# A change to a kernel

A Trainium2 kernel in Tile for eight cores. Each change is traced through the code before it is run; then its result is given, and at the end why.

## The inputs

From the reference program:

~~~python
kernel_name = 'mk_seq_preln_d2_jaxref_r8_026ea9'
~~~

The reference program's inputs, by name, type and shape, before any split over the cores:

~~~text
L0_attn_x: bfloat16 [2, 1024, 128]
L0_attn_W_Q: bfloat16 [16, 64, 128]
L0_attn_b_Q: bfloat16 [16, 64]
L0_attn_W_K: bfloat16 [16, 64, 128]
L0_attn_b_K: bfloat16 [16, 64]
L0_attn_W_V: bfloat16 [16, 64, 128]
L0_attn_b_V: bfloat16 [16, 64]
L0_attn_W_O: bfloat16 [16, 128, 64]
L0_attn_b_O: bfloat16 [128]
L0_ffn_wg_red: bfloat16 [16, 128]
L0_ffn_wg: bfloat16 [8, 16]
L0_ffn_w1: bfloat16 [8, 128, 512]
L0_ffn_b1: bfloat16 [8, 512]
L0_ffn_w2: bfloat16 [8, 512, 128]
L0_ffn_b2: bfloat16 [8, 128]
L1_attn_fc1_w: bfloat16 [128, 128]
L1_attn_fc1_b: bfloat16 [128]
L1_attn_in_proj_w: bfloat16 [512, 128]
L1_attn_conv_w: bfloat16 [256, 4]
L1_attn_conv_b: bfloat16 [256]
L1_attn_x_proj_w: bfloat16 [40, 256]
L1_attn_dt_proj_w: bfloat16 [256, 8]
L1_attn_dt_proj_b: bfloat16 [256]
L1_attn_A_log: bfloat16 [256, 16]
L1_attn_D: bfloat16 [256]
L1_attn_out_proj_w: bfloat16 [128, 256]
L1_attn_fc2_w: bfloat16 [128, 128]
L1_attn_fc2_b: bfloat16 [128]
L1_ffn_gate_w: bfloat16 [8, 128]
L1_ffn_gate_b: bfloat16 [8]
L1_ffn_rms_w: bfloat16 [8]
L1_ffn_w1: bfloat16 [8, 128, 256]
L1_ffn_b1: bfloat16 [8, 256]
L1_ffn_w2: bfloat16 [8, 256, 128]
L1_ffn_b2: bfloat16 [8, 128]
~~~

## The kernel

This version passes the check below. Parts that the changes do not touch are left out, as marked.

~~~python
import ml_dtypes
import numpy as np
import concourse.bass as bass
from concourse import mybir
BF = mybir.dt.bfloat16
F32 = mybir.dt.float32
I32 = mybir.dt.int32
AF = mybir.ActivationFunctionType
ALU = mybir.AluOpType
AX = mybir.AxisListType
ET = mybir.EngineType
G8 = [list(range(8))]
# ... lines 13 to 23 left out
def _consts():
    bf = ml_dtypes.bfloat16
    ident = np.eye(128, dtype=np.float32)
# ... lines 27 to 35 left out
    blk = np.zeros((4, 512), np.float32)
    for j in range(4):
        blk[j, j * 128 : j * 128 + 128] = 1.0
    return dict(
        ident=ident.astype(bf), identf=ident, sel=sel2.astype(bf), red=red.astype(bf),
        hmask=np.repeat(np.eye(4, dtype=np.float32), 32, 0).astype(bf),
        ineg=ineg.astype(bf), blk=blk.astype(bf),
    )
def kernel(tc, ins, outs):
    nc = tc.nc
    V, S, P, T, SP = nc.vector, nc.scalar, nc.gpsimd, nc.tensor, nc.sync
    I = {k.replace("L0_", "a_").replace("L1_", "b_"): v[(slice(None),) * len(v.shape)] for k, v in ins.items()}
    cst = {k: nc.inline_tensor(v, name="k_" + k) for k, v in _consts().items()}
    with (
        tc.sbuf_pool(name="w", bufs=1) as W,
        tc.sbuf_pool(name="wk", bufs=2) as K,
        tc.psum_pool(name="ps", bufs=2) as PS,
# ... lines 53 to 55 left out
    ):
        def big(name="big", dt=F32):
            return PS.tile([128, 1024], dt, tag="big", bufs=2, name=name)
        def acc(name="acc"):
            return PS.tile([128, 512], F32, tag="acc", bufs=1, name=name)
        def sm(name="sm", dt=F32):
            return PS.tile([128, 512 if dt == F32 else 1024], dt, tag="sm", bufs=3, name=name)
        def wt(shape, dt, name):
            return W.tile(shape, dt, name=name)
        ones = wt([128, 128], BF, "ones")
        V.memset(ones[:], 1.0)
        def warm(n, kind=None):
            wp = (kind or sm)("warm")
            for _ in range(n):
                T.matmul(wp[:, 0:512].rearrange("p (a b) -> p a b", a=4), lhsT=ones[:], rhs=ones[:].unsqueeze(1).to_broadcast([128, 4, 128]), start=True, stop=True)
        apid = S.partition_id()
        xb = wt([128, 2, 128], BF, "xb")
        for i in range(2):
            own = S.snap((apid % 4) * 256 + i * 128)
            S.dma_start(out=xb[:, i, :], in_=I["a_attn_x"][0, bass.ds(own, 128), :])
        xs_ = [wt([128, 2, 128], BF, f"xs{j}") for j in range(4)]
        def load_x(j):
            SP.dma_start(out=xs_[j][:], in_=I["a_attn_x"][0, j * 256 : j * 256 + 256, :].rearrange("(p i) d -> p i d", p=128))
# ... lines 79 to 81 left out
        SP.dma_start(out=wk[:], in_=I["a_attn_W_K"].rearrange("(a h) (k two) d -> (h k) a (two d)", a=4, two=2))
        SP.dma_start(out=wq[:], in_=I["a_attn_W_Q"].rearrange("(a h) (k two) d -> (h k) a (two d)", a=4, two=2))
        ident = wt([128, 128], BF, "ident")
        SP.dma_start(out=ident[:], in_=cst["ident"][:, :])
        load_x(1)
        S.preload_act_table_set("natural_log_exp_and_others")
        bq = wt([4, 128, 2], BF, "bq")
        P.dma_start(out=bq[:], in_=I["a_attn_b_Q"].rearrange("(a h) (k two) -> a (h k) two", a=4, two=2))
        wv = wt([128, 8, 128], BF, "wv")
        SP.dma_start(out=wv[:], in_=I["a_attn_W_V"].rearrange("h k d -> (h k) d").rearrange("(p a) d -> p a d", a=8))
# ... lines 92 to 97 left out
        SP.dma_start(out=identf[:], in_=cst["identf"][:, :])
        wo = wt([128, 16, 64], BF, "wo")
        SP.dma_start(out=wo[:], in_=I["a_attn_W_O"].rearrange("h d k -> d h k"))
        bv = wt([8, 128], BF, "bv")
        SP.dma_start(out=bv[:], in_=I["a_attn_b_V"].rearrange("(a h) k -> a (h k)", h=2))
        bo = wt([1, 128], BF, "bo")
        SP.dma_start(out=bo[:], in_=I["a_attn_b_O"].unsqueeze(0))
        wgr = wt([16, 128], BF, "wgr")
        SP.dma_start(out=wgr[:], in_=I["a_ffn_wg_red"][:, :])
        wg = wt([8, 16], BF, "wg")
        SP.dma_start(out=wg[:], in_=I["a_ffn_wg"][:, :])
        blk = wt([128, 512], BF, "blk")
        b1r = wt([128, 4, 128], BF, "b1r")
        c1r = wt([128, 2, 128], BF, "c1r")
        for t in (blk, b1r, c1r):
            V.memset(t[:], 0.0)
        b1v = I["a_ffn_b1"].rearrange("e h -> (e h)").rearrange("(a o j p) -> o j a p", a=4, o=2, j=4)
        c1v = I["b_ffn_b1"].rearrange("e h -> (e h)").rearrange("(a o j p) -> o j a p", a=2, o=2, j=4)
        for o in range(2):
            SP.dma_start(out=blk[64 * o : 64 * o + 4, :], in_=cst["blk"][:, :])
            SP.dma_start(out=b1r[64 * o : 64 * o + 4], in_=b1v[o])
        b2 = wt([8, 128], BF, "b2")
        SP.dma_start(out=b2[:], in_=I["a_ffn_b2"][:, :])
        w1 = [wt([128, 2, 512], BF, f"w1_{e}") for e in range(4)]
        w2 = [wt([128, 8, 128], BF, f"w2_{e}") for e in range(4)]
        for e in range(4):
            SP.dma_start(out=w1[e][:], in_=I["a_ffn_w1"][2 * e : 2 * e + 2].rearrange("e d h -> d e h"))
            SP.dma_start(out=w2[e][:], in_=I["a_ffn_w2"][2 * e : 2 * e + 2].rearrange("e (t p) d -> p (e t) d", p=128))
# ... lines 126 to 131 left out
        for j in range(4):
            o = SP.snap(((pid + j) % 4) * 64)
            rows = slice((j % 2) * 64, (j % 2) * 64 + 64)
            cols = slice(j * 64, j * 64 + 64)
            SP.dma_start(out=inpx[rows, j // 2, :], in_=I["b_attn_in_proj_w"][bass.ds(o, 64), :])
            SP.dma_start(out=cwb[:, cols, :], in_=I["b_attn_conv_w"][bass.ds(o, 64), :].unsqueeze(0).to_broadcast([128, 64, 4]))
            SP.dma_start(out=cw5[0:4, cols], in_=I["b_attn_conv_w"][bass.ds(o, 64), :].rearrange("c w -> w c"))
            SP.dma_start(out=convb[:, cols], in_=I["b_attn_conv_b"][bass.ds(o, 64)].unsqueeze(0))
            SP.dma_start(out=xpw[:, 64 + j * 64 : 128 + j * 64], in_=I["b_attn_x_proj_w"][:, bass.ds(o, 64)])
            if j == 3:
                SP.dma_start(out=xpw[:, 0:64], in_=I["b_attn_x_proj_w"][:, bass.ds(o, 64)])
        inpz = wt([64, 128], BF, "inpz")
        oz = SP.snap((pid % 4) * 64 + 256)
        SP.dma_start(out=inpz[:], in_=I["b_attn_in_proj_w"][bass.ds(oz, 64), :])
        fc1 = wt([128, 128], BF, "fc1")
        SP.dma_start(out=fc1[:], in_=I["b_attn_fc1_w"][:, :])
        fc1b = wt([128, 1], BF, "fc1b")
# ... lines 149 to 156 stand in the diff
            SP.dma_start(out=alog[64 * n : 64 * n + 64, :], in_=I["b_attn_A_log"][:, :])
            SP.dma_start(out=dD16[64 * n : 64 * n + 64, :], in_=I["b_attn_D"].unsqueeze(1))
        sel = wt([128, 8, 128], BF, "sel")
        SP.dma_start(out=sel[:], in_=cst["sel"][:, :].rearrange("p (k f) -> p k f", k=8))
        ineg = wt([5, 4], BF, "ineg")
        SP.dma_start(out=ineg[:], in_=cst["ineg"][:, :])
        red = wt([128, 8, 64], BF, "red")
        SP.dma_start(out=red[:], in_=cst["red"][:, :].rearrange("p (k f) -> p k f", k=8))
        outp = wt([128, 256], BF, "outp")
        SP.dma_start(out=outp[:], in_=I["b_attn_out_proj_w"][:, :])
        fc2 = wt([128, 128], BF, "fc2")
        SP.dma_start(out=fc2[:], in_=I["b_attn_fc2_w"][:, :])
        fc2b = wt([1, 128], BF, "fc2b")
        SP.dma_start(out=fc2b[:], in_=I["b_attn_fc2_b"].unsqueeze(0))
        gw = wt([8, 128], BF, "gw")
        SP.dma_start(out=gw[:], in_=I["b_ffn_gate_w"][:, :])
        gb = wt([1, 8], BF, "gb")
        SP.dma_start(out=gb[:], in_=I["b_ffn_gate_b"].unsqueeze(0))
        rw16 = wt([1, 8], BF, "rw16")
        SP.dma_start(out=rw16[:], in_=I["b_ffn_rms_w"].unsqueeze(0))
        for o in range(2):
            SP.dma_start(out=c1r[64 * o : 64 * o + 4], in_=c1v[o])
        c2 = wt([8, 128], BF, "c2")
        SP.dma_start(out=c2[:], in_=I["b_ffn_b2"][:, :])
        v1w = wt([128, 8, 256], BF, "v1w")
        SP.dma_start(out=v1w[:], in_=I["b_ffn_w1"].rearrange("e d h -> d e h"))
        v2w = wt([128, 16, 128], BF, "v2w")
        SP.dma_start(out=v2w[:], in_=I["b_ffn_w2"].rearrange("e (t p) d -> p (e t) d", p=128))
        eps = wt([128, 1], F32, "eps")
# ... lines 186 to 193 stand in the diff
        V.memset(f1b5[:], 0.0)
        e4 = wt([1, 5], BF, "e4")
        V.memset(e4[:], 0.0)
        V.memset(e4[:, 4:5], 1.0)
        yz = wt([64, 2, 1024], BF, "yz")
        P.memset(yz[:], 0.0)
        mhalf = wt([128, 2], F32, "mhalf")
        P.memset(mhalf[:], -0.5)
        vpid = V.partition_id()
        vb = V.snap(vpid // 4)
        tpid = T.partition_id()
        tb = T.snap(tpid // 4)
        eidx = wt([128, 8], F32, "eidx")
        for e in range(8):
            P.memset(eidx[:, e : e + 1], float(8 - e))
        def stats(src, n, name):
            st = K.tile([128, n, 6], F32, name=name + "st", tag=f"lnst{n}")
            mv = K.tile([128, n, 2], F32, name=name + "mv", tag=f"lnmv{n}", bufs=4)
# ... lines 212 to 216 left out
        def rstd_act(mv, n, name):
            rs = K.tile([128, n], F32, name=name + "rs", tag=f"lnrs{n}", bufs=4)
            S.activation(out=rs[:], in_=mv[:, :, 1], func=AF.Ln, bias=eps[:])
            S.activation(out=rs[:], in_=rs[:], func=AF.Exp, scale=-0.5)
            return rs
        def rstd(v, n, name, e=1e-5):
            rs = K.tile([128, n], F32, name=name + "rp", tag=f"lnrp{n}", bufs=4)
# ... lines 224 to 226 left out
        def run(*lists):
            lists = [list(x) for x in lists]
            while any(lists):
                for x in lists:
                    if x:
                        x.pop(0)()
# ... lines 233 to 238 left out
        def make_m():
            mps = [big("mp"), big("mp")]
            for a in range(4):
                for two in range(2):
                    for h in range(4):
# ... lines 244 to 246 left out
                        T.matmul(mps[h // 2][:, o : o + 128], lhsT=wq[r, a, c], rhs=wk[r, a, c], start=(two == 0), stop=(two == 1),
                                 tile_position=(32 * h, 0), skip_group_check=True)
            return mps
        def evac_m(mps, a0, a1):
            for g in range(2):
                S.copy(M[:].rearrange("p (a h) d -> p h a d", h=4)[:, 2 * g : 2 * g + 2, a0:a1],
# ... lines 253 to 255 left out
        class Ln1:
# ... lines 257 to 277 left out
            def tr(self, i=None):
                self.tp = sm("tp", BF)
                for k in range(2) if i is None else (i,):
                    T.transpose(self.tp[:, k * 128 : k * 128 + 128], self.xn[:, k, :], ident[:])
            def copy(self, eng, i=None):
                c = slice(0, 256) if i is None else slice(i * 128, i * 128 + 128)
                (S.copy if eng is S else V.tensor_copy)(self.dst[:, c], self.tp[:, c])
        Yall = wt([128, 32, 128], BF, "Yall")
        def make_y(i):
# ... lines 287 to 290 left out
            V.tensor_add(Yall[:, 4 * i : 4 * i + 4, :], yp[:].rearrange("p (h q) -> p h q", h=4), cb[:, 4 * hq : 4 * hq + 4].unsqueeze(2).to_broadcast([128, 4, 128]))
# ... lines 292 to 301 left out
        warm(5)
# ... lines 303 to 312 left out
        for two in range(2):
            T.transpose(bp[:, two * 4 : two * 4 + 4], bq[:, :, two], ident[0:4, 0:4])
# ... lines 315 to 318 left out
        V.tensor_tensor(out=bqb[:], in0=bqT[:].unsqueeze(3).to_broadcast([128, 2, 4, 4]), in1=hmask[:].unsqueeze(1).unsqueeze(1).to_broadcast([128, 2, 4, 4]), op=ALU.mult)
        xn1[0].copy(V)
        wp = acc("wvp")
        wp = wp[:].bitcast(BF)
        for a in range(8):
            T.transpose(wp[:, a * 128 : a * 128 + 128], wv[:, a, :], ident[:])
# ... lines 325 to 336 left out
        warm(3)
        S.copy(wvT[:].rearrange("d (p a) -> d a p", a=8), wp.rearrange("d (a p) -> d a p", a=8))
# ... lines 339 to 343 left out
        flg = wt([1, 1], I32, "flg")
        fs = wt([128, 32], F32, "fs")
        msq = []
        def flag_a():
            for a in range(2):
                m = K.tile([128, 8, 128], F32, name="msq", tag="dA", bufs=4)
                P.tensor_mul(m[:], M[:, 8 * a : 8 * a + 8, :], M[:, 8 * a : 8 * a + 8, :])
                msq.append(m)
        def flag_b(a):
            V.reduce_sum(fs[:, 4 * a : 4 * a + 4], msq[a // 2][:, 4 * (a % 2) : 4 * (a % 2) + 4, :], axis=AX.X)
        def flag_c():
            V.tensor_scalar_mul(fs[:, 0:16], fs[:, 0:16], 1.0 / M_LIM)
            V.scalar_tensor_tensor(out=fs[:, 16:32], in0=cb[:], scalar=1.0 / C_LIM, in1=cb[:], op0=ALU.mult, op1=ALU.mult)
        def flag_d():
            fp = sm("fp")
# ... lines 359 to 365 stand in the diff
        def prep_wo(i):
            wp = sm("wop", BF)
            for a in range(4):
                T.transpose(wp[:, a * 128 : a * 128 + 128], wo[:, 8 * i + 2 * a : 8 * i + 2 * a + 2, :].rearrange("p h k -> p (h k)"), ident[:])
            if i == 0:
                T.transpose(wp[:, 512:520], bv[:], ident[0:8, 0:8])
            V.tensor_copy(woT[:, 4 * i : 4 * i + 4].rearrange("p a d -> p (a d)"), wp[:, 0:512])
            if i == 0:
                V.tensor_copy(bvT[:], wp[:, 512:520])
        ccol = wt([128, 1], BF, "ccol")
        def prep_crow_a():
            cp = sm("cp")
            for a in range(8):
                T.matmul(cp[:, 0:1], lhsT=woT[:, a, :], rhs=bvT[:, a : a + 1], start=(a == 0), stop=(a == 7))
            V.tensor_copy(ccol[:], cp[:, 0:1])
        def prep_crow_b():
            cp = sm("cpr")
            T.matmul(cp[0:1, 0:128], lhsT=ccol[:], rhs=ident[:], start=True, stop=False)
            T.matmul(cp[0:1, 0:128], lhsT=ones[0:1, 0:1], rhs=bo[:], start=False, stop=True)
# ... lines 385 to 417 left out
        def prep_conv_a():
            V.tensor_copy(f1b5[:, 0:4], fc1b[:].to_broadcast([128, 4]))
            mp = sm("inpT", BF)
            for ct in range(2):
                T.transpose(mp[:, ct * 128 : ct * 128 + 128], inpx[:, ct, :], ident[:])
            T.transpose(mp[:, 256:320], inpz[:], ident[0:64, 0:64])
            V.tensor_copy(inpT[:], mp[:, 0:256])
            V.tensor_copy(zT[:], mp[:, 256:320])
        def prep_conv_b():
            mp = sm("WxTp")
            T.matmul(mp[:, 0:256], lhsT=fc1[:], rhs=inpT[:], start=True, stop=True)
            T.matmul(mp[:, 256:320], lhsT=fc1[:], rhs=zT[:], start=True, stop=True)
            for n in range(2):
                T.matmul(mp[64 * n : 64 * n + 64, 320:321], lhsT=zT[:], rhs=fc1b[:], start=True, stop=True)
            V.tensor_copy(Wx0[:], mp[:, 0:256])
            V.tensor_copy(WzT[:], mp[:, 256:320])
            V.tensor_copy(bz[:], mp[:, 320:321])
        def prep_conv_c():
            cv = cwb[:].rearrange("p c w -> p w c")
            V.tensor_mul(WxT[:, :, 64:320], Wx0[:].unsqueeze(1).to_broadcast([128, 4, 256]), cv)
            V.tensor_copy(WxT[:, :, 0:64], WxT[:, :, 256:320])
# ... lines 439 to 443 left out
        def prep_conv_d(mp):
            V.tensor_mul(biasL[:, 64:320], mp[0:5, 0:256], cw5[:])
            V.tensor_mul(biasL[:, 0:64], mp[0:5, 192:256], cw5[:, 192:256])
        def prep_conv_e():
            mp = sm("bTp")
            for n in range(2):
                for ct in range(2):
                    c0 = (64 if n == 0 else 0) + ct * 128
                    T.matmul(mp[:, 2 * n + ct : 2 * n + ct + 1], lhsT=biasL[0:5, c0 : c0 + 128], rhs=ineg[:, 3:4], start=True, stop=True)
            V.tensor_copy(biasT[:], mp[:, 0:4])
# ... lines 454 to 460 left out
        def prep_xp():
            mp = sm("xpT", BF)
            for v in range(4):
                T.transpose(mp[:, v * 40 : v * 40 + 40], xpw[:, vcol(v) : vcol(v) + 128], ident[0:40, 0:40])
            V.tensor_copy(xpTs[:].rearrange("p a b -> p (a b)"), mp[:, 0:160])
            mp = sm("dtwTp", BF)
            T.transpose(mp[0:8, 0:64], dtw[:], ident[0:64, 0:64])
            V.tensor_copy(dtwT[:], mp[0:8, 0:64])
        def prep_bc():
            for v in range(4):
                P.tensor_copy(Bl[:, v], xpTs[:, v, 8:24].unsqueeze(1).to_broadcast([128, 8, 16]))
                P.tensor_copy(Cl[:, v], xpTs[:, v, 24:40].unsqueeze(1).to_broadcast([128, 8, 16]))
# ... lines 473 to 480 left out
        def prep_A():
            S.activation(out=Aex[:], in_=alog[:], func=AF.Exp)
            dD = wt([128, 1], F32, "dD")
            P.tensor_copy(dD[:], dD16[:])
            for n in range(2):
                r = slice(64 * n, 64 * n + 64)
                P.tensor_scalar_mul(diagD[r, :], ident[r, 64 * n : 64 * n + 64], dD[r, :])
            P.tensor_scalar_mul(Aex[:], Aex[:], -1.0)
            P.tensor_mul(Asel[:].rearrange("p k (c n) -> p (k c) n", n=16), sel[:].rearrange("p k (c n) -> p (k c) n", n=16),
                         Aex[:].unsqueeze(1).to_broadcast([128, 64, 16]))
# ... lines 491 to 495 left out
        def prep_out_a():
            mp = sm("fc2T", BF)
            T.transpose(mp[:, 0:128], fc2[:], ident[:])
            T.transpose(mp[:, 128:136], gw[:], ident[0:8, 0:8])
# ... lines 500 to 502 left out
            T.matmul(mp[:, 0:8], lhsT=ones[0:1, :], rhs=rw16[:], start=True, stop=True)
            T.matmul(mp[0:1, 128:256], lhsT=ones[0:8, 0:1], rhs=c2[:], start=True, stop=True)
# ... lines 505 to 515 left out
        x2Tb = [wt([128, 128], BF, f"x2Tb{i}") for i in range(2)]
# ... lines 517 to 521 left out
        def norm_quad(i, op, width=4):
            rc = K.tile([128, 4, 1], F32, name="rc", tag="rc")
            ov = op[:, 0:260].rearrange("p (h k) -> p h k", h=4)
            V.reciprocal(rc[:], ov[:, :, 64:65])
            V.tensor_mul(Ob[i][:], ov[:, :, 0:64], rc[:].to_broadcast([128, 4, 64]))
        def ot_quad(i):
            qh, hq = i // 4, i % 4
            tp = sm("otp", BF)
            for a in range(2):
                T.transpose(tp[:, a * 128 : a * 128 + 128], Ob[i][:, 2 * a : 2 * a + 2, :].rearrange("p h k -> p (h k)"), ident[:])
            V.tensor_copy(OT[:, 2 * hq : 2 * hq + 2, qh * 128 : qh * 128 + 128], tp[:, 0:256].rearrange("p (a q) -> p a q", a=2))
        def chain_a0(qh, ap_=None):
            ap_ = ap_ or sm("ap_")
            for hp in range(6):
                T.matmul(ap_[:, 0:128], lhsT=OT[:, hp, qh * 128 : qh * 128 + 128], rhs=woT[:, hp, :], start=(hp == 0), stop=False, skip_group_check=True)
            return ap_
        def chain_a(qh, ap_=None):
            ap_ = ap_ or chain_a0(qh)
            T.matmul(ap_[:, 0:128], lhsT=ones[0:1, :], rhs=crow[:], start=False, stop=False, skip_group_check=True)
            for hp in range(6, 8):
                T.matmul(ap_[:, 0:128], lhsT=OT[:, hp, qh * 128 : qh * 128 + 128], rhs=woT[:, hp, :], start=False, stop=(hp == 7), skip_group_check=True)
            V.tensor_add(x1[:, qh, :], ap_[:, 0:128], xb[:, qh, :])
            return stats([x1[:, qh, :]], 1, f"l2{qh}")
        def chain_b(qh, mv, rs=None):
            rs = rs if rs is not None else rstd(mv[:, :, 1], 1, f"l2{qh}")
            xn2 = K.tile([128, 128], F32, name="xn2", tag="xn2")
            apply(xn2[:], x1[:, qh, :], mv, rs, 0)
            return xn2
        def chain_c(qh, xn2):
            tp = sm("x2T")
            T.transpose(tp[:, 0:128], xn2[:], identf[:])
            V.tensor_copy(x2Tb[qh][:], tp[:, 0:128])
            V.tensor_copy(x2Tf[qh][:], tp[:, 0:128])
        def chain_d(qh):
            gp = sm("glog")
            T.matmul(gp[:, 0:8], lhsT=x2Tf[qh][:], rhs=WgT[:], start=True, stop=True)
            lm = K.tile([128, 1], F32, name="lm", tag="lm")
            V.reduce_max(lm[:], gp[:, 0:8], axis=AX.X)
            V.tensor_scalar(out=gsub[qh][:], in0=gp[:, 0:8], scalar1=lm[:], scalar2=None, op0=ALU.subtract)
            eq = K.tile([128, 8], F32, name="eq", tag="eq")
            V.scalar_tensor_tensor(out=eq[:], in0=gp[:, 0:8], scalar=lm[:], in1=eidx[:], op0=ALU.is_equal, op1=ALU.mult)
            first = K.tile([128, 1], F32, name="first", tag="first")
            V.reduce_max(first[:], eq[:], axis=AX.X)
            V.tensor_scalar(out=gm[qh][:], in0=eq[:], scalar1=first[:], scalar2=None, op0=ALU.is_equal)
        def gate_exp(qh, fast):
            S.activation(out=gsub[qh][:], in_=gsub[qh][:], func=AF.Exp if fast else AF.Tanh, scale=1.0 if fast else 0.5)
        def chain_e(qh, fast):
            if fast:
                V.reduce_sum(score[qh][:], gsub[qh][:], axis=AX.X)
            else:
                V.tensor_scalar(out=gsub[qh][:], in0=gsub[qh][:], scalar1=-1.0, scalar2=1.0, op0=ALU.mult, op1=ALU.add)
                V.reciprocal(gsub[qh][:], gsub[qh][:])
                V.reduce_sum(score[qh][:], gsub[qh][:], axis=AX.X)
                V.tensor_scalar(out=score[qh][:], in0=score[qh][:], scalar1=2.0, scalar2=-8.0, op0=ALU.mult, op1=ALU.add)
            V.reciprocal(score[qh][:], score[qh][:])
            V.tensor_scalar_mul(gm[qh][:], gm[qh][:], score[qh][:])
        def chain_f(qh):
# ... lines 579 to 584 stand in the diff
            for i in range(2):
                T.matmul(sc[:, i * 512 : i * 512 + 512], lhsT=xnT[it % 4][:, i * 128 : i * 128 + 128],
                         rhs=Yall[:, it // 4 * 4 : it // 4 * 4 + 4, :].rearrange("p h q -> p (h q)"), start=True, stop=True)
            return sc
        def av(it):
            qd, sp = it // 4, it % 4
            if sp == 0:
                ops[qd] = acc("op")
            op = ops[qd]
            for i in range(2):
                for h in range(4):
                    T.matmul(op[:, h * 65 : h * 65 + 65], lhsT=Es[it][:, i, h * 128 : h * 128 + 128],
                             rhs=vaug[:, 2 * sp + i, 4 * (qd % 4) + h, :],
                             start=(sp == 0 and i == 0 and h == 0), stop=(sp == 3 and i == 1), skip_group_check=True)
            if sp == 3:
                norm_quad(qd, op)
        st_ = {}
        misc = {
            0: [lambda: warm(3), xn1[2].apply, xn1[3].apply, xn1[2].tr, lambda: xn1[2].copy(V), lambda: make_v(0)],
# ... lines 604 to 632 left out
        for it in range(32):
            E = K.tile([128, 2, 512], BF, name="E", tag="row", bufs=13)
            Es[it] = E
            S.activation(out=E[:].rearrange("p a b -> p (a b)"), in_=sc[:], func=AF.Exp, scale=0.125)
            if it + 1 < 32:
                sc = qk(it + 1)
            if it >= 2:
                av(it - 2)
            if 0 < it < 16:
                make_v(it)
            for f in misc.get(it, []):
                f()
        av(30)
        rv = nc.values_load(flg[0:1, 0:1], min_val=0, max_val=1,
                            skip_runtime_bounds_check_because="the flag is the result of a comparison, 0 or 1")
# ... lines 648 to 659 stand in the diff
                    nm = K.tile([128, 1], F32, name="nm", tag="nm")
                    V.reduce_max(nm[:], ss[:], axis=AX.X)
# ... lines 662 to 672 stand in the diff
                rc = K.tile([128, 2, 1], F32, name="src", tag="src")
                ov = op[:, 0:130].rearrange("p (h k) -> p h k", h=2)
                V.reciprocal(rc[:], ov[:, :, 64:65])
                so = K.tile([128, 2, 64], BF, name="so", tag="so")
                V.tensor_mul(so[:], ov[:, :, 0:64], rc[:].to_broadcast([128, 2, 64]))
                tp = sm("sotp", BF)
                T.transpose(tp[:, 0:128], so[:].rearrange("p h k -> p (h k)"), ident[:])
                V.tensor_copy(OT[:].rearrange("p a q -> p (a q)")[:, bass.ds((i % 8) * 256 + (i // 8) * 128, 128)], tp[:, 0:128])
            tp = sm("obp", BF)
            for a in range(2):
                T.transpose(tp[:, a * 128 : a * 128 + 128], OT[:, 6 + a, 128:256], ident[:])
            V.tensor_copy(Ob[7][:].rearrange("p h k -> p (h k)"), tp[:, 0:256])
            mv = chain_a(0)
            chain_c(0, chain_b(0, mv))
            chain_d(0)
# ... lines 688 to 716 stand in the diff
            for o in range(2):
                for t in range(4):
                    T.matmul(yp[:, o * 128 : o * 128 + 128], lhsT=hTs[s][:, o * 512 + t * 128 : o * 512 + t * 128 + 128],
                             rhs=w2[ep][:, o * 4 + t, :], start=(t == 0), stop=(t == 3))
            if ep == 2:
                T.matmul(yp[:, 256:384], lhsT=gmT[qh][:], rhs=b2[:], start=True, stop=True)
            def stt(o, first=None):
                V.scalar_tensor_tensor(out=accs[qh][o][:], in0=yp[:, o * 128 : o * 128 + 128], scalar=gm[qh][:, 2 * ep + o : 2 * ep + o + 1],
                                       in1=first if first is not None else accs[qh][o][:], op0=ALU.mult, op1=ALU.add)
            a0, a1 = accs[qh]
            if ep == 0:
                return [lambda: stt(0, x1[:, qh, :]), lambda: V.tensor_scalar_mul(a1[:], yp[:, 128:256], gm[qh][:, 1:2])]
            if ep == 3:
                return [lambda: stt(0),
                        lambda: V.scalar_tensor_tensor(out=x2[:, qh, :], in0=yp[:, 128:256], scalar=gm[qh][:, 7:8], in1=a0[:], op0=ALU.mult, op1=ALU.add)]
            if ep == 2:
                return [lambda: stt(0), lambda: stt(1), lambda: V.tensor_add(a1[:], a1[:], yp[:, 256:384]), lambda: V.tensor_add(a0[:], a0[:], a1[:])]
            return [lambda: stt(0), lambda: stt(1)]
        x3T = [wt([128, 128], BF, f"x3T{i}") for i in range(2)]
        ev = wt([128, 8, 256], BF, "ev")
        def ln3(qh, beside=()):
            mv = stats([x2[:, qh, :]], 1, f"l3{qh}")
            rs = rstd(mv[:, :, 1], 1, f"l3{qh}")
            for f in beside:
                f()
            xn3 = K.tile([128, 128], BF, name="xn3", tag="xn3")
            apply(xn3[:], x2[:, qh, :], mv, rs, 0)
            return xn3
        def ln3_t(qh, xn3):
# ... lines 746 to 799 stand in the diff
        u = wt([128, 2, 2, 512], BF, "u")
        zs = wt([128, 512], BF, "zs")
        def seq(t0, cnt):
            return xs[:, bass.ds(tb * 1024 + t0, cnt)]
        def conv(n, ct, o):
            c0 = vcol(2 * n + ct)
            for w in (3, 2, 1, 0):
                d = 3 - w if n == 0 else 0
                T.matmul(o[:, d:512], lhsT=WxT[:, w, c0 : c0 + 128], rhs=seq(n * 512 + w - 3 + d, 512 - d), start=(w == 3), stop=False, skip_group_check=True)
                if w == 3 and n == 0:
                    T.matmul(o[:, 0:3], lhsT=biasL[:, c0 : c0 + 128], rhs=ineg[:, 0:3], start=False, stop=False, skip_group_check=True)
            S.activation(out=u[:, n, ct, :], in_=o[:, 0:512], func=AF.Silu, bias=biasT[:, 2 * n + ct : 2 * n + ct + 1])
        conv(0, 0, sm("up00"))
        conv(0, 1, sm("up01"))
        zp = big("zp")
        for m in range(2):
            T.matmul(zp[0:64, m * 512 : m * 512 + 512], lhsT=WzT[:], rhs=seq(m * 512, 512), start=True, stop=True)
        for m in range(2):
            S.activation(out=zs[64 * m : 64 * m + 64, :], in_=zp[0:64, m * 512 : m * 512 + 512], func=AF.Silu, bias=bz[0:64, :])
# ... lines 819 to 821 left out
        conv(1, 1, big("up11"))
        S.preload_act_table_set("natural_log_exp_and_others")
        for ct in range(2):
            for n in range(2):
                T.matmul(dp[64 * n : 64 * n + 64, :], lhsT=WdT[:, 2 * n + ct, :], rhs=u[:, n, ct, :], start=False, stop=(ct == 1), skip_group_check=True)
        Bb = wt([128, 1024], BF, "Bb")
        Cb = wt([128, 1024], BF, "Cb")
        def bc(dst, lw):
            bp = big("bp")
# ... lines 831 to 840 left out
        S.activation(out=sp1[:], in_=dp[:], func=AF.Exp)
        S.activation(out=sp1[:], in_=sp1[:], func=AF.Ln, bias=1.0)
        S.copy(Cb[:], cbp[:])
        dt = wt([128, 512], BF, "dt")
        V.scalar_tensor_tensor(out=dt[:], in0=dp[:], scalar=88.0, in1=sp1[:], op0=ALU.max, op1=ALU.min)
        du = wt([128, 512], BF, "du")
        for n in range(2):
            r = slice(64 * n, 64 * n + 64)
            V.tensor_mul(du[r, :], dt[r, :], u[r, n, 0, :])
        def dta(k):
            ap2 = big("dA")
            for n in range(2):
                r = slice(64 * n, 64 * n + 64)
                T.matmul(ap2[:, n * 512 : n * 512 + 512], lhsT=Asel[r, k, :], rhs=dt[r, :], start=True, stop=True)
            dA = K.tile([128, 1024], F32, name="dA", tag="dA", bufs=4)
# ... lines 856 to 862 stand in the diff
                c = slice(n * 512, n * 512 + 512)
                T.matmul(dup[n][:] if k == 0 else dup[:, c], lhsT=sel[r, k, :], rhs=du[r, :], start=True, stop=True)
# ... lines 865 to 871 stand in the diff
        dA, dB, hS, hC = {}, {}, {}, {}
        def scan(k, halves=1):
            hS[k] = K.tile([128, 1024], BF, name="hs", tag="row", bufs=13)
            for n in range(halves):
                c = slice(n * 1024 // halves, (n + 1) * 1024 // halves)
                V.tensor_tensor_scan(out=hS[k][:, c], data0=dA[k][:, c], data1=dB[k][:, c], initial=0.0 if n == 0 else hS[k][:, 511:512],
                                     op0=ALU.mult, op1=ALU.add)
        def times_c(k, engs):
            hC[k] = K.tile([128, 1024], BF, name="hc", tag="row", bufs=13)
            for n, eng in enumerate(engs):
                c = slice(n * 1024 // len(engs), (n + 1) * 1024 // len(engs))
                eng.tensor_mul(hC[k][:, c], hS[k][:, c], Cb[:, c])
        def reduce_k(k, last=False):
            for n in range(2):
                T.matmul(ya[n][64 * n : 64 * n + 64, :], lhsT=red[:, k, :], rhs=hC[k][:, n * 512 : n * 512 + 512], start=False, stop=last,
                         skip_group_check=True)
# ... lines 888 to 892 left out
        ya = [acc("ya0"), sm("ya1")]
        for n in range(2):
            r = slice(64 * n, 64 * n + 64)
            T.matmul(ya[n][r, :], lhsT=diagD[r, :], rhs=u[r, n, 0, :], start=True, stop=False, skip_group_check=True)
# ... lines 897 to 916 left out
        warm(4, big)
# ... lines 918 to 925 left out
        warm(4, big)
# ... lines 927 to 937 left out
        with tc.collective(replica_groups=G8, shared_outs=[ey[:]], sems=1) as cc:
            (recv,) = cc.sems
            inc = cc.remote_dma_broadcast_einops(ey[:], yz[:].rearrange("p b (s f) -> p (b s) f", s=4), remote_sem=recv, rearrange="R p S f -> S p R f")
            cc.wait_inc(recv, inc, acquire=[ey[:]])
        S.preload_act_table_set("gelu_and_others")
        warm(8, big)
        x3 = wt([128, 2, 128], F32, "x3")
        x4T = [wt([128, 128], BF, f"x4T{i}") for i in range(2)]
        mvs, rss = [], []
        eyv = ey[:].rearrange("p o (i f) -> p o f i", i=2)
        for i in range(2):
            mp = sm("mo")
            T.matmul(mp[:, 0:128], lhsT=ones[0:1, :], rhs=fc2b[:], start=True, stop=False)
# ... lines 951 to 956 left out
        def ffn_bias(a, hps):
            for o in range(2):
                T.matmul(hps[o], lhsT=c1r[64 * o : 64 * o + 64, a, :], rhs=blk[64 * o : 64 * o + 64, :], start=True, stop=True, tile_position=(64 * o, 0))
            return hps
        def ffn_mm1(i, a, hps):
            for o in range(2):
                for j in range(4):
                    k = a * 8 + o * 4 + j
                    T.matmul(hps[o][:, j * 128 : j * 128 + 128], lhsT=v1w[:, k // 2, (k % 2) * 128 : (k % 2) * 128 + 128], rhs=x4T[i][:], start=False, stop=True,
                             skip_group_check=True)
        def ffn_gelu(hp):
            hT = K.tile([128, 1024], BF, name="hT1", tag="row", bufs=13)
            if isinstance(hp, list):
                for o in range(2):
                    S.activation(out=hT[:, o * 512 : o * 512 + 512], in_=hp[o][:], func=AF.Gelu)
            else:
                S.activation(out=hT[:], in_=hp[:], func=AF.Gelu)
# ... lines 974 to 989 stand in the diff
            T.matmul(o, lhsT=ones[0:1, :], rhs=gb[:], start=False, stop=True)
        ln4(0)
        ffn_mm1(0, 0, banks(hp00))
        h0 = [ffn_gelu(hp00)]
# ... lines 994 to 1001 stand in the diff
        ffn_mm1(1, 0, banks(hp10))
        l1 = wt([128, 2, 8], F32, "l1")
        V.tensor_copy(l1[:].rearrange("p a e -> p (a e)"), gp[:, 0:16])
        sq = wt([128, 2, 8], F32, "sq")
        V.tensor_mul(sq[:], l1[:], l1[:])
        ms = wt([128, 2], F32, "ms")
        V.reduce_sum(ms[:], sq[:], axis=AX.X)
        rm = rstd(ms[:], 2, "rms", e=8.0 * float(np.finfo(np.float32).eps))
        V.tensor_mul(l1[:], l1[:], rwb[:].to_broadcast([128, 2, 8]))
        lm1 = wt([128, 2], F32, "lm1")
        V.reduce_max(lm1[:], l1[:], axis=AX.X)
        V.tensor_sub(l1[:], l1[:], lm1[:].unsqueeze(2).to_broadcast([128, 2, 8]))
        V.tensor_mul(l1[:], l1[:], rm[:].unsqueeze(2).to_broadcast([128, 2, 8]))
        th1 = wt([128, 2, 8], F32, "th1")
        ng = wt([128, 2], F32, "ng")
        def gate1():
            S.activation(out=th1[:], in_=l1[:], func=AF.Tanh, scale=float(np.sqrt(8.0)))
# ... lines 1019 to 1025 left out
        def ffn_out(yp, hT, a):
            if a == 0:
                T.matmul(yp[:, 0:128], lhsT=ones[0:1, :], rhs=c2s[:], start=True, stop=False)
            for k in range(8 * a, 8 * a + 8):
                T.matmul(yp[:, 0:128], lhsT=hT[:, (k % 8) * 128 : (k % 8) * 128 + 128], rhs=v2w[:, k, :], start=False, stop=(k == 15))
        def fin(i, yp):
            V.scalar_tensor_tensor(out=xo[i][:], in0=yp[:, 0:128], scalar=ng[:, i : i + 1], in1=x3[:, i, :], op0=ALU.mult, op1=ALU.add)
        h1 = [ffn_gelu(hp10)]
        gate1()
        hp11 = big("hp11")
        ffn_bias(1, banks(hp11))
        ffn_mm1(1, 1, banks(hp11))
# ... lines 1038 to 1046 left out
        with tc.collective(replica_groups=G8, shared_outs=[eo[0][:], eo[1][:]], sems=2) as cc:
            for i in range(2):
                inc = cc.remote_dma_broadcast_einops(eo[i][:], xo[i][:], remote_sem=cc.sems[i], repeat="R p f -> S p R f")
            for i in range(2):
                cc.wait_inc(cc.sems[i], inc, acquire=[eo[i][:]])
        for i, eng in enumerate((SP, S)):
            eng.dma_start(out=outs[0][:, :, :].flatten().rearrange("(r j p d) -> j p r d", r=8, j=2, p=128)[i], in_=eo[i][:])
~~~

## The check

Each version is built for the chip and then run in the instruction-level simulator with its race detector on. The run must end, and the outputs must be finite and agree with the reference within bounds. A version can fail by a data race, a semaphore race, a deadlock, NaN or inf, wrong values, a read of memory that it has not written, or a refusal by the build. The simulator fills memory that was never written with NaN and refuses most reads of bytes that still belong to an earlier tile. Tile gives a tile its slot at its first write; tiles of one tag take their slots in the order in which the code first writes them, while other ready work may be reordered; a deadlock over slots is found when the kernel is built.

## Change 1, to the kernel above

~~~diff
--- before.py
+++ after.py
@@ -149,8 +149,9 @@
         SP.dma_start(out=fc1b[:], in_=I["b_attn_fc1_b"].unsqueeze(1))
         dtw = wt([64, 8], BF, "dtw")
         SP.dma_start(out=dtw[:], in_=I["b_attn_dt_proj_w"][:, :])
-        dtbr = wt([1, 64], BF, "dtbr")
-        SP.dma_start(out=dtbr[:], in_=I["b_attn_dt_proj_b"].unsqueeze(0))
+        dtbr = wt([128, 64], BF, "dtbr")
+        V.memset(dtbr[:], 0.0)
+        SP.dma_start(out=dtbr[0:1, :], in_=I["b_attn_dt_proj_b"].unsqueeze(0))
         alog = wt([128, 16], BF, "alog")
         dD16 = wt([128, 1], BF, "dD16")
         for n in range(2):
@@ -186,8 +187,6 @@
         V.memset(eps[:], 1e-5)
         vaug = wt([128, 8, 16, 65], BF, "vaug")
         V.memset(vaug[:, :, :, 64:65], 1.0)
-        ones5 = wt([1, 512], BF, "ones5")
-        V.memset(ones5[:], 1.0)
         onesf = wt([128, 1], F32, "onesf")
         V.memset(onesf[:], 1.0)
         f1b5 = wt([128, 5], BF, "f1b5")
@@ -359,7 +358,7 @@
             T.matmul(fp[0:1, 0:32], lhsT=onesf[:], rhs=fs[:], start=True, stop=True)
             fm = wt([1, 1], F32, "fm")
             V.reduce_max(fm[:], fp[0:1, 0:32], axis=AX.X)
-            V.tensor_scalar(out=flg[:], in0=fm[:], scalar1=1.0, scalar2=None, op0=ALU.is_lt)
+            V.tensor_scalar(out=flg[:], in0=fm[:], scalar1=1.0, scalar2=None, op0=ALU.is_gt)
         woT = wt([128, 8, 128], BF, "woT")
         crow = wt([1, 128], BF, "crow")
         bvT = wt([128, 8], BF, "bvT")
@@ -579,6 +578,28 @@
             gp = sm("gmT")
             T.transpose(gp[0:8, 0:128], gm[qh][:], identf[:])
             V.tensor_copy(gmT[qh][:], gp[0:8, 0:128])
+        hTs = {}
+        accs = [[wt([128, 128], F32, f"moe{i}{o}") for o in range(2)] for i in range(2)]
+        def moe_bias(s, hps=None):
+            ep = s % 4
+            hps = hps or big("hps")
+            for o in range(2):
+                T.matmul(hps[:, o * 512 : o * 512 + 512], lhsT=b1r[64 * o : 64 * o + 64, ep, :], rhs=blk[64 * o : 64 * o + 64, :], start=True, stop=True,
+                         tile_position=(64 * o, 0), skip_group_check=True)
+            return hps
+        def moe_mm1(s, hps=None):
+            qh, ep = s // 4, s % 4
+            hps = moe_bias(s, hps)
+            for o in range(2):
+                for t in range(4):
+                    c = o * 512 + t * 128
+                    T.matmul(hps[:, c : c + 128], lhsT=w1[ep][:, o, t * 128 : t * 128 + 128], rhs=x2Tb[qh][:], start=False, stop=True,
+                             skip_group_check=True)
+            return hps
+        def moe_gelu(s, hps):
+            hT = K.tile([128, 1024], BF, name="hT", tag="row", bufs=13)
+            S.activation(out=hT[:], in_=hps[:], func=AF.Gelu)
+            hTs[s] = hT
         ops = {}
         def qk(it):
             sc = big("sc")
@@ -648,12 +669,12 @@
         warm(2)
         av(31)
         ap_ = chain_a0(1)
-        warm(2)
+        hps = [moe_mm1(0), moe_mm1(1)]
         def slow_attention():
             with tc.For_i(0, 16) as i:
                 op = acc("sop")
                 for h in range(2):
-                    ss = big("ss")
+                    ss = hps[h]
                     for j in range(4):
                         T.matmul(ss[:, j * 256 : j * 256 + 256], lhsT=Yall[:, bass.ds(2 * i + h, 1), :].rearrange("p o q -> p (o q)"), rhs=xnT[j][:],
                                  start=True, stop=True)
@@ -662,11 +683,11 @@
                     V.tensor_scalar_mul(nm[:], nm[:], -0.125)
                     Eq = K.tile([128, 1024], BF, name="Eq", tag="row", bufs=13)
                     S.activation(out=Eq[:], in_=ss[:], func=AF.Exp, scale=0.125, bias=nm[:])
-                    tp = big("etp", BF)
+                    tp = hps[h][:].bitcast(BF)
                     for st in range(8):
                         T.transpose(tp[:, st * 128 : st * 128 + 128], Eq[:, st * 128 : st * 128 + 128], ident[:])
                     Et = K.tile([128, 8, 128], BF, name="Et", tag="row", bufs=13)
-                    V.tensor_copy(Et[:].rearrange("p a b -> p (a b)"), tp[:])
+                    V.tensor_copy(Et[:].rearrange("p a b -> p (a b)"), tp[:, 0:1024])
                     for st in range(8):
                         T.matmul(op[:, h * 65 : h * 65 + 65], lhsT=Et[:, st, :], rhs=vaug[:, st, bass.ds((i % 8) * 2 + h, 1), :].rearrange("p o k -> p (o k)"),
                                  start=(h == 0 and st == 0), stop=(st == 7), skip_group_check=True)
@@ -688,29 +709,10 @@
             gate_exp(0, True)
             chain_e(0, True)
             chain_a0(1, ap_)
+            for s in range(2):
+                moe_mm1(s, hps[s])
         with tc.If(rv > 0, preferred_fallthrough_block=False):
             slow_attention()
-        S.preload_act_table_set("gelu_and_others")
-        hTs = {}
-        accs = [[wt([128, 128], F32, f"moe{i}{o}") for o in range(2)] for i in range(2)]
-        def moe_bias(s):
-            ep = s % 4
-            hps = big("hps")
-            for o in range(2):
-                T.matmul(hps[:, o * 512 : o * 512 + 512], lhsT=b1r[64 * o : 64 * o + 64, ep, :], rhs=blk[64 * o : 64 * o + 64, :], start=True, stop=True,
-                         tile_position=(64 * o, 0))
-            return hps
-        def moe_mm1(s, hps=None):
-            qh, ep = s // 4, s % 4
-            hps = hps or moe_bias(s)
-            for o in range(2):
-                for t in range(4):
-                    c = o * 512 + t * 128
-                    T.matmul(hps[:, c : c + 128], lhsT=w1[ep][:, o, t * 128 : t * 128 + 128], rhs=x2Tb[qh][:], start=False, stop=True,
-                             skip_group_check=True)
-            hT = K.tile([128, 1024], BF, name="hT", tag="row", bufs=13)
-            S.activation(out=hT[:], in_=hps[:], func=AF.Gelu)
-            hTs[s] = hT
         def moe_mm2(s):
             qh, ep = s // 4, s % 4
             yp = sm("yp0")
@@ -746,54 +748,56 @@
             tp = sm("x3T", BF)
             T.transpose(tp[:, 0:128], xn3[:], ident[:])
             V.tensor_copy(x3T[qh][:], tp[:, 0:128])
-        hp = moe_bias(0)
+        S.preload_act_table_set("gelu_and_others")
+        def step1(s):
+            moe_gelu(s, moe_mm1(s))
+        for s in range(2):
+            moe_gelu(s, hps[s])
         ot_quad(7)
         mv = chain_a(1, ap_)
-        moe_mm1(0, hp)
-        moe_mm1(1)
+        run(moe_mm2(0))
+        step1(2)
         xn2 = chain_b(1, mv)
-        run(moe_mm2(0))
-        moe_mm1(2)
+        run(moe_mm2(1))
         chain_f(0)
         chain_c(1, xn2)
-        run(moe_mm2(1))
+        step1(3)
         chain_d(1)
         gate_exp(1, False)
-        moe_mm1(3)
+        run(moe_mm2(2))
         chain_e(1, False)
-        run(moe_mm2(2))
-        moe_mm1(4)
+        step1(4)
         run(moe_mm2(3))
         chain_f(1)
-        moe_mm1(5)
+        step1(5)
+        prep_conv_a()
         run(moe_mm2(4))
         xn3 = ln3(0)
-        moe_mm1(6)
+        step1(6)
+        prep_conv_b()
         run(moe_mm2(5))
         ln3_t(0, xn3)
-        moe_mm1(7)
+        prep_conv_c()
+        step1(7)
         S.preload_act_table_set("silu_and_others")
         with tc.collective(replica_groups=G8, shared_outs=[ev[:]], sems=2) as cc:
             for qh in range(2):
                 if qh == 1:
                     run(moe_mm2(6))
-                    prep_conv_a()
                     run(moe_mm2(7))
-                    xn3 = ln3(1, [prep_conv_b])
                     bL = prep_conv_d0()
+                    xn3 = ln3(1, [lambda: prep_conv_d(bL)])
                     prep_xp()
-                    warm(3, big)
+                    warm(2, big)
                     ln3_t(1, xn3)
                 inc = cc.remote_dma_broadcast_einops(ev[:, :, qh * 128 : qh * 128 + 128], x3T[qh][:], remote_sem=cc.sems[qh], repeat="R p f -> S p R f")
             for qh in range(2):
                 cc.wait_inc(cc.sems[qh], inc, acquire=[ev[:]])
         dp = acc("dp")
         for n in range(2):
-            T.matmul(dp[64 * n : 64 * n + 64, :], lhsT=dtbr[:], rhs=ones5[:], start=True, stop=False, skip_group_check=True)
-        prep_conv_d(bL)
-        prep_conv_c()
+            T.matmul(dp[64 * n : 64 * n + 64, :].rearrange("p (a b) -> p a b", a=4), lhsT=dtbr[:], rhs=ones[:].unsqueeze(1).to_broadcast([128, 4, 128]), start=True, stop=False, skip_group_check=True)
+        prep_conv_e()
         prep_dt()
-        prep_conv_e()
         prep_bc()
         warm(3, big)
         xs = ev[:].rearrange("p r f -> p (r f)")
@@ -856,7 +860,7 @@
             S.activation(out=dA[:], in_=ap2[:], func=AF.Exp)
             return dA
         def dbu(k):
-            dBu = K.tile([128, 1024], BF, name="dBu", tag="row", bufs=13)
+            dBu = K.tile([128, 1024], BF, name="dBu", tag="dBu", bufs=4)
             dup = [sm("dup0"), sm("dup0")] if k == 0 else big("dup")
             for n in range(2):
                 r = slice(64 * n, 64 * n + 64)
@@ -865,7 +869,7 @@
                 if k == 0:
                     V.tensor_mul(dBu[:, c], dup[n][:], Bb[:, c])
             if k > 0:
-                dus = K.tile([128, 1024], BF, name="dus", tag="row", bufs=13)
+                dus = K.tile([128, 1024], BF, name="dus", tag="dus", bufs=2)
                 S.copy(dus[:], dup[:])
                 P.tensor_mul(dBu[:], dus[:], Bb[:])
             return dBu
@@ -974,16 +978,15 @@
             return hT
         def banks(hp):
             return [hp[o][:] for o in range(2)] if isinstance(hp, list) else [hp[:, o * 512 : o * 512 + 512] for o in range(2)]
-        hp00, hp01 = big("hp00"), big("hp01")
-        for a, hp in ((0, hp00), (1, hp01)):
+        hp00, hp01, hp10 = big("hp00"), big("hp01"), [acc("hp10"), sm("hp10")]
+        for a, hp in ((0, hp00), (1, hp01), (0, hp10)):
             ffn_bias(a, banks(hp))
-        warm(2)
         xn4 = wt([128, 2, 128], BF, "xn4")
+        x4p = sm("x4T", BF)
         def ln4(i):
             apply(xn4[:, i, :], x3[:, i, :], mvs[i], rss[i], 0)
-            tp = sm("x4T", BF)
-            T.transpose(tp[:, 0:128], xn4[:, i, :], ident[:])
-            V.tensor_copy(x4T[i][:], tp[:, 0:128])
+            T.transpose(x4p[:, i * 128 : i * 128 + 128], xn4[:, i, :], ident[:])
+            V.tensor_copy(x4T[i][:], x4p[:, i * 128 : i * 128 + 128])
         def gate(i):
             o = gp[:, i * 8 : i * 8 + 8]
             T.matmul(o, lhsT=x4T[i][:], rhs=gwT[:], start=True, stop=False)
@@ -994,8 +997,6 @@
         ln4(1)
         ffn_mm1(0, 1, banks(hp01))
         h0.append(ffn_gelu(hp01))
-        hp10 = [acc("hp10"), sm("hp10")]
-        ffn_bias(0, banks(hp10))
         gp = sm("g1")
         gate(0)
         gate(1)
~~~

### Trace

**Step 1, the hunks.**
1. `dtbr` becomes [128, 64], zeroed by V, with row 0 loaded by SP.
2. `ones5` is removed.
3. The flag compare changes from `is_lt` to `is_gt`.
4. `moe_bias`, `moe_mm1` and `moe_gelu` move up. The bias step takes an optional tile, and Gelu is split off.
5. `hps = [moe_mm1(0), moe_mm1(1)]` is issued before the `If` and takes both `big` slots. The slow path reuses these tiles as `ss` and `tp`.
6. The slow path ends by redoing `moe_mm1` for s = 0, 1.
7. The MoE schedule is reordered, and `prep_conv_a` to `prep_conv_e` move.
8. The `dp` seed matmul takes K = 128.
9. `dBu` and `dus` leave tag `row` for tags of 4 and 2 slots.
10. `hp10` is allocated earlier, and `x4p` is one `sm` tile for both transposes.

**Step 2, `dtbr` and the seed.** Does the wider contraction alter the sum? `lhsT=dtbr[:]` is 128×64, `rhs` is `ones` broadcast to [128, 4, 128], and the output `dp[64n:64n+64, :]` is viewed as [64, 4, 128]. Rows 1 to 127 of `dtbr` are zero from `V.memset(dtbr[:], 0.0)`; row 0 holds the bias through the later DMA. The overlap is a write after a write on one tile, which Tile orders. Each column therefore gets bias·1 plus 127 zeros, as before. `ones` is fully set by `V.memset(ones[:], 1.0)`. The only printed use of `ones5` was the replaced line; the left-out lines cannot be searched.

**Step 3, the flag.** `flg` is now 1 when the scaled maximum exceeds 1, and `If(rv > 0)` then runs the slow attention. Before, a small maximum took the slow path. The new sense sends bounded data down the fast path and leaves the max-subtracting path for large data. Does the fast path have everything the slow path gave? The slow body runs `chain_a(0)` to `chain_e(0, True)`. For the fast path these must come from `misc`, whose lines 604 to 632 are left out. Printed evidence agrees with that. The slow body recomputes `Ob[7]` and calls `chain_a0(1, ap_)` a second time, so it overwrites results already made. `chain_b` has an `rs` argument that no printed call uses, and the calls that make `crow`, `woT` and the fast path's `gm[0]` are also out of sight. The writer of `x2Tb[0]` before the new `moe_mm1(0)` is not printed, so this is not fully closed.

**Step 4, `big` slots around the `If`.** Two slots exist. For it = 30, `sc = qk(31)` is the last `sc`; its reader is the Exp at it = 31. `hps[0]` then takes the slot of `sc` 30 and `hps[1]` that of `sc` 31, each freed by an Exp already issued. `warm(2)` uses `sm`. Does anything ask for `big` before `moe_gelu(0)` and `moe_gelu(1)`? The slow body now uses `hps[h]` for both `ss` and `tp`, `op` is `acc`, and the chains use `sm`. After the `If` come the two Gelus; the next `big` is in `step1(2)`. No third holder arises.

**Step 5, values in `hps`.** The bias writes columns 0:512 and 512:1024, one bank each, with `start=True`. The eight `start=False` matmuls then find the written bits set and add. The two row tiles (0,0) and (64,0) go to different banks, so the row-tile rule on one bank, as the Trainium skill states it, is kept.
On the slow path, for h = 0, the four `ss` matmuls each complete on their own, `reduce_max` and Exp read them, and then eight transposes write `tp[:, 0:1024]` in bf16, which is 2 KiB: bank 0 only. The bitcast has 2048 columns, and the copy is cut to `tp[:, 0:1024]`, matching the [128, 8, 128] `Et`. The transposes wait for Exp by a write after a read. The body's last action rewrites `hps[s]`, starting with a fresh `start=True` bias, so the stale transposes are replaced. `x2Tb[0]` is then the slow one through `chain_c(0, ...)`. Gelu depends on the accesses inside the `If`, which Tile schedules as one unit.

**Step 6, MoE order.** Readers against writers:
- `moe_mm2(0)` and `(1)` need `gm[0]`, made before.
- `chain_f(0)` writes `gmT[0]` before `moe_mm2(2)`, the ep = 2 reader.
- `step1(4)` reads `x2Tb[1]`, written by `chain_c(1, xn2)` earlier.
- `moe_mm2(4)` reads `gm[1]` after `chain_e(1, False)`, and `x1[:, 1]` after `chain_a(1, ap_)`.
- `chain_f(1)` precedes `moe_mm2(6)`.
- `hTs[2]` to `hTs[7]` are each set by their `step1` before their `moe_mm2`.
- `accs` sees ep 0, 1, 2, 3 in order.

`ap_` holds one of three `sm` slots until `chain_a(1, ap_)`, with only `ot_quad(7)` needing another. That ordering holds.

**Step 7, conv preparation.** `prep_conv_a` writes `inpT`, `zT` and `f1b5`, `prep_conv_b` writes `Wx0`, and `prep_conv_c` multiplies `Wx0` by `cwb` into `WxT`; they are called in that order. `prep_conv_d0`, whose body is left out, still follows a and b. `prep_conv_d(bL)` runs as `beside` in `ln3(1)`, freeing `bL` sooner than before. `prep_conv_e` then reads `biasL`, and `conv` reads `biasT` later. `prep_dt` follows `prep_xp`. `warm(2, big)` allocates an unread tile, and the hps of step 7 is read by its Gelu first.

**Step 8, `dBu` and `dus`.** Could four `dBu` slots be too few? `dBu` k is freed by scan k, as is `dA` k, whose tag also has four. The schedule at 897 to 916 is left out; if `dbu` ran more than four ahead of the scans in code order, the build would find a cycle, and nothing printed shows that. `dus` is consumed by the `P.tensor_mul` of the same call, so two suffice. Both P operands are SBUF, since `S.copy` evacuates `dup`, so GpSimd stays off PSUM. Growth is 6·2 KiB − 1 KiB = 11 KiB per partition. The full total cannot be formed; the large printed tiles (row 26 KiB, dA 16, vaug 16.25, w1 and w2 16, Yall 8 and others) come to roughly 150 KiB, well below 208.

**Step 9, the tail.** `sm` first writes run mo, mo, hp10, x4p, g1. `hp10[1]` takes the third slot and lives until `ffn_gelu(hp10)`. `x4p` needs the first mo released, but its transpose already needs `x3`, which must read mo. `g1` takes the second mo's slot. `x4p` ends at the copy in `ln4(1)`, freeing a slot for a later output tile. `acc("hp10")` follows `ya0`, which is read before the exchange.
In `x4p`, the i = 1 transpose and the V copy of columns 0:128 share a bank; Tile serializes same-bank pairs of engines in a tile, and the transposes do not accumulate, so the cleared bits are harmless. `hp10`'s bias bits stay set in banks of their own until `ffn_mm1(1, 0, ...)`.

**Step 10, weighing.** No printed line yields a fault. The riskiest new access is the read of `x2Tb[0]` by `moe_mm1(0)` ahead of the `If`. Its fast-path writer is out of sight, though the former code also had no other place for it than `misc` on that path. For the slow path, `moe_mm1(s, hps[s])` closes it. Second is the four-slot `dBu` lookahead, matched by `dA`. The forecast is that the version passes.

Verdict before the run: it passes the check (chance of passing: 81 in 100).

### Result

The version passed the check.

## Why change 1 passed

A near version deadlocked:

~~~text
concourse.bass_interp.DeadlockException: Deadlock detected!
Tile ss_1250 (needed by I-1237, BassTileLoopBlock from kernel.py::674) is waiting for a slot of tag 'big' of pool 'ps' (bufs=2); all of that tag's slots are held by hps_1214, hps_1225.
If the tiles on a line above must be live at the same time, raise bufs= for their tag or give some of them another tag.
Core 0 deadlocked waiting for tile slot ss_1250 (space=PSUM, bytes=524288, tag=Some("big_ps_101")) in instruction I-1237
Core 0, ins I-1316, InstMatmult from kernel.py::704 deadlocked waiting for instruction I-1314, InstTensorCopy from kernel.py::701 to complete in instruction I-1316
[cut]
~~~

From that version to this one:

~~~diff
--- before.py
+++ after.py
@@ -675,5 +675,5 @@
                 op = acc("sop")
                 for h in range(2):
-                    ss = big("ss")
+                    ss = hps[h]
                     for j in range(4):
                         T.matmul(ss[:, j * 256 : j * 256 + 256], lhsT=Yall[:, bass.ds(2 * i + h, 1), :].rearrange("p o q -> p (o q)"), rhs=xnT[j][:],
@@ -684,9 +684,9 @@
                     Eq = K.tile([128, 1024], BF, name="Eq", tag="row", bufs=13)
                     S.activation(out=Eq[:], in_=ss[:], func=AF.Exp, scale=0.125, bias=nm[:])
-                    tp = big("etp", BF)
+                    tp = hps[h][:].bitcast(BF)
                     for st in range(8):
                         T.transpose(tp[:, st * 128 : st * 128 + 128], Eq[:, st * 128 : st * 128 + 128], ident[:])
                     Et = K.tile([128, 8, 128], BF, name="Et", tag="row", bufs=13)
-                    V.tensor_copy(Et[:].rearrange("p a b -> p (a b)"), tp[:])
+                    V.tensor_copy(Et[:].rearrange("p a b -> p (a b)"), tp[:, 0:1024])
                     for st in range(8):
                         T.matmul(op[:, h * 65 : h * 65 + 65], lhsT=Et[:, st, :], rhs=vaug[:, st, bass.ds((i % 8) * 2 + h, 1), :].rearrange("p o k -> p (o k)"),
~~~

The riskiest place is tag `big`, which has `bufs=2`. `hps = [moe_mm1(0), moe_mm1(1)]` writes two `big` tiles before the `If`. Both stay live across it, because `moe_mm1(s, hps[s])` rewrites them inside and `moe_gelu(s, hps[s])` reads them afterwards. Neither slot can be released while the slow body runs, so any new `big` tile in that body waits for ever.

The near version asked for one: `ss = big("ss")`, and also `tp = big("etp", BF)`. Its message says so directly: `ss_1250`, needed by the loop block, waits for tag `big`, whose slots are all held by `hps_1214` and `hps_1225`. The build found this, so no program existed. The message names only the `ss` request; that `etp` would have stuck next is likely, not run.

In this version `ss = hps[h]` and `tp = hps[h][:].bitcast(BF)` borrow the held tiles, so the body takes no third slot. The scores and transposes overwrite the early first-layer result, and the closing `moe_mm1(s, hps[s])` recomputes it from the slow path's `x2Tb[0]`, starting from a fresh `start=True` bias. The deciding rule, a slot is held until its tile's last access, comes from Tile and the message. Which arm the check's inputs took is not shown.

On a chip. No chip run of this version is shown, and a pass in the simulator leaves that open.

The trace in hindsight. The forecast was right. Step 4 decided it: two `big` slots, both held by `hps`, no third holder in the slow body; step 5 added the rewrite that makes the borrowing sound. The near message confirms that a third request would have been fatal.

Step 6 is false in "with only `ot_quad(7)` needing another": while `ap_` is held, the slow body also takes `sm` tiles `sotp`, `obp`, its own `ap_` from `chain_a(0)`, `x2T` and `glog`. The pass settles that this builds.

Step 8's "roughly 150 KiB" is a guess: the tiles it lists sum to 82.25 KiB. Its claim that running `dbu` more than four ahead of the scans in code order would make a cycle does not follow either: `scan(k)` reads only `dA[k]` and `dB[k]`, so a deeper lookahead need not make a cycle. Steps 3, 8, 9 and 10 rested on left-out lines. The pass settles the build doubts: the `dBu` slots and SBUF space.

To carry over. When a change moves a PSUM allocation ahead of a conditional and reads it afterwards, count the slots of its tag that stay held across the branch, and check every allocation of that tag inside the body. Where the body reuses the held tiles, check that it rewrites them before the later read.
